# Reordering the front half: key/value weight column sums moved to ScalarE, with V/skip rows, edge-count groups and key/value tiles interleaved differently

A Trainium2 kernel in raw Bass, reviewed for correctness before it was run.

## The reference

~~~python
import numpy as np
import jax
import jax.numpy as jnp
def _softmax(x, axis=-1):
    return jax.nn.softmax(x, axis=axis)
def _gelu(x):
    return jax.nn.gelu(x, approximate=True)
def _silu(x):
    return jax.nn.silu(x)
def _sigmoid(x):
    return jax.nn.sigmoid(x)
def _layernorm(x, axis=-1, eps=1e-05):
    m = jnp.mean(x, axis=axis, keepdims=True)
    v = jnp.var(x, axis=axis, keepdims=True)
    return (x - m) / jnp.sqrt(v + eps)
def _scatter_add(tgt, idx, src, axis=0):
    return tgt.at[idx].add(src)
def _segment_sum(src, seg, n):
    return jax.ops.segment_sum(src, seg, n)
kernel_name = 'mk_gps_d1_gnn_r32_c95ee0'
def setup_inputs(seed: int=0):
    np.random.seed(seed)
    _w = jnp.asarray
    def _rec_inputs():
        import jax
        import jax.numpy as jnp
        _gk = jax.random.key(seed)
        x = -8.776e-05 + 1 * jax.random.normal(jax.random.fold_in(_gk, 1), (625, 256), jnp.float32)
        src = jax.random.randint(jax.random.fold_in(_gk, 2), (20000,), 0, 625, jnp.int32)
        dst = jax.random.randint(jax.random.fold_in(_gk, 3), (20000,), 0, 625, jnp.int32)
        _o = jnp.argsort(dst, stable=True)
        src = src[_o]
        dst = dst[_o]
        return (x, src, dst)
    x, src, dst = _rec_inputs()
    def _L0_gnn_setup():
        import jax, jax.numpy as jnp
        import numpy as np
        N = 625
        E = 10000
        IN = 256
        H = 4
        C = 64
        D = H * C
        LN_EPS = 1e-05
        key = jax.random.key(seed)
        ks = jax.random.split(key, 8)
        w = lambda k, sh: jax.random.normal(k, sh, jnp.float32) * 0.05
        return {'x': jax.random.normal(ks[0], (N, IN), jnp.float32), 'edge_index': jax.random.randint(ks[1], (2, E), 0, N, dtype=jnp.int32), 'Wq': w(ks[2], (IN, D)), 'bq': jnp.zeros((D,), jnp.float32), 'Wk': w(ks[3], (IN, D)), 'bk': jnp.zeros((D,), jnp.float32), 'Wv': w(ks[4], (IN, D)), 'bv': jnp.zeros((D,), jnp.float32), 'Wskip': w(ks[5], (IN, D)), 'bskip': jnp.zeros((D,), jnp.float32), 'gamma': jnp.ones((D,), jnp.float32), 'beta_ln': jnp.zeros((D,), jnp.float32)}
    _L0_gnn_all = _L0_gnn_setup()
    _L0_gnn_in = {k: v for k, v in _L0_gnn_all.items() if k in ('Wq', 'bq', 'Wk', 'bk', 'Wv', 'bv', 'Wskip', 'bskip', 'gamma', 'beta_ln')}
    del _L0_gnn_all
    def _L0_mix_setup():
        import jax, jax.numpy as jnp
        import numpy as np
        HEADS, DIM_HEAD = (8, 64)
        EPS = 1e-05
        def instance_norm(t):
            mu = jnp.mean(t, axis=-1, keepdims=True)
            var = jnp.mean((t - mu) ** 2, axis=-1, keepdims=True)
            return (t - mu) * jax.lax.rsqrt(var + EPS)
        key = jax.random.key(seed)
        k1, k2, k3, k4 = jax.random.split(key, 4)
        B, N, D = (8, 256, 256)
        inner = HEADS * DIM_HEAD
        x = jax.random.normal(k1, (B, N, D), jnp.float32)
        w_qkv = jax.random.normal(k2, (3 * inner, D), jnp.float32) / np.sqrt(D).astype(np.float32)
        w_out = jax.random.normal(k3, (D, inner), jnp.float32) / np.sqrt(inner).astype(np.float32)
        b_out = 0.01 * jax.random.normal(k4, (D,), jnp.float32)
        return {'x': x, 'w_qkv': w_qkv, 'w_out': w_out, 'b_out': b_out}
    _L0_mix_all = _L0_mix_setup()
    _L0_mix_in = {k: v for k, v in _L0_mix_all.items() if k in ('w_qkv', 'w_out', 'b_out')}
    del _L0_mix_all
    def _L0_ffn_setup():
        import jax, jax.numpy as jnp
        import numpy as np
        B, T, C = (64, 384, 256)
        NH, NKV = (4, 2)
        HD = C // NH
        NREP = NH // NKV
        NE, TOPK = (8, 2)
        HID = int(8 / 3 * C)
        EPS_RMS = 1e-06
        def _rope_tables(t_len):
            inv_freq = 1.0 / 10000.0 ** (np.arange(0, HD, 2, dtype=np.float32) / HD)
            t = np.arange(t_len, dtype=np.float32)
            freqs = np.outer(t, inv_freq)
            emb = np.concatenate([freqs, freqs], axis=-1)
            return (jnp.asarray(np.cos(emb)), jnp.asarray(np.sin(emb)))
        def _rotate_half(x):
            h = x.shape[-1] // 2
            return jnp.concatenate([-x[..., h:], x[..., :h]], axis=-1)
        def _rmsnorm(v, w):
            return v * jax.lax.rsqrt(jnp.mean(v * v, axis=-1, keepdims=True) + EPS_RMS) * w
        key = jax.random.key(seed)
        ks = jax.random.split(key, 10)
        s = lambda k, shape: jax.random.normal(k, shape, jnp.float32) * 0.02
        return {'x': jax.random.normal(ks[0], (B, T, C), jnp.float32), 'ln1_w': jnp.ones((C,), jnp.float32), 'ln2_w': jnp.ones((C,), jnp.float32), 'wq': s(ks[1], (NH * HD, C)), 'wk': s(ks[2], (NKV * HD, C)), 'wv': s(ks[3], (NKV * HD, C)), 'wo': s(ks[4], (C, C)), 'router_w': s(ks[5], (NE, C)), 'w1': s(ks[6], (NE, HID, C)), 'w2': s(ks[7], (NE, C, HID)), 'w3': s(ks[8], (NE, HID, C))}
    _L0_ffn_all = _L0_ffn_setup()
    _L0_ffn_in = {k: v for k, v in _L0_ffn_all.items() if k in ('ln1_w', 'ln2_w', 'wq', 'wk', 'wv', 'wo', 'router_w', 'w1', 'w2', 'w3')}
    del _L0_ffn_all
    return {'x': x, 'src': src, 'dst': dst, 'L0_gnn_Wq': _L0_gnn_in['Wq'], 'L0_gnn_bq': _L0_gnn_in['bq'], 'L0_gnn_Wk': _L0_gnn_in['Wk'], 'L0_gnn_bk': _L0_gnn_in['bk'], 'L0_gnn_Wv': _L0_gnn_in['Wv'], 'L0_gnn_bv': _L0_gnn_in['bv'], 'L0_gnn_Wskip': _L0_gnn_in['Wskip'], 'L0_gnn_bskip': _L0_gnn_in['bskip'], 'L0_gnn_gamma': _L0_gnn_in['gamma'], 'L0_gnn_beta_ln': _L0_gnn_in['beta_ln'], 'L0_mix_w_qkv': _L0_mix_in['w_qkv'], 'L0_mix_w_out': _L0_mix_in['w_out'], 'L0_mix_b_out': _L0_mix_in['b_out'], 'L0_ffn_ln1_w': _L0_ffn_in['ln1_w'], 'L0_ffn_ln2_w': _L0_ffn_in['ln2_w'], 'L0_ffn_wq': _L0_ffn_in['wq'], 'L0_ffn_wk': _L0_ffn_in['wk'], 'L0_ffn_wv': _L0_ffn_in['wv'], 'L0_ffn_wo': _L0_ffn_in['wo'], 'L0_ffn_router_w': _L0_ffn_in['router_w'], 'L0_ffn_w1': _L0_ffn_in['w1'], 'L0_ffn_w2': _L0_ffn_in['w2'], 'L0_ffn_w3': _L0_ffn_in['w3']}
def reference(x, src, dst, L0_gnn_Wq, L0_gnn_bq, L0_gnn_Wk, L0_gnn_bk, L0_gnn_Wv, L0_gnn_bv, L0_gnn_Wskip, L0_gnn_bskip, L0_gnn_gamma, L0_gnn_beta_ln, L0_mix_w_qkv, L0_mix_w_out, L0_mix_b_out, L0_ffn_ln1_w, L0_ffn_ln2_w, L0_ffn_wq, L0_ffn_wk, L0_ffn_wv, L0_ffn_wo, L0_ffn_router_w, L0_ffn_w1, L0_ffn_w2, L0_ffn_w3):
    import jax
    import jax.numpy as jnp
    def _L0_gnn_ref(x, edge_index, Wq, bq, Wk, bk, Wv, bv, Wskip, bskip, gamma, beta_ln):
        import jax, jax.numpy as jnp
        import numpy as np
        N = 625
        E = 10000
        IN = 256
        H = 4
        C = 64
        D = H * C
        LN_EPS = 1e-05
        src = edge_index[0]
        dst = edge_index[1]
        q = (x @ Wq + bq).reshape(N, H, C)
        k = (x @ Wk + bk).reshape(N, H, C)
        v = (x @ Wv + bv).reshape(N, H, C)
        scale = 1.0 / jnp.sqrt(jnp.float32(C))
        alpha = jnp.einsum('ehc,ehc->eh', q[dst], k[src]) * scale
        m = jax.ops.segment_max(alpha, dst, num_segments=N)
        m = jnp.where(jnp.isfinite(m), m, 0.0)
        a = jnp.exp(alpha - m[dst])
        denom = jax.ops.segment_sum(a, dst, num_segments=N)
        a = a / (denom[dst] + 1e-16)
        msg = a[:, :, None] * v[src]
        agg = jax.ops.segment_sum(msg, dst, num_segments=N)
        out = agg.reshape(N, D) + (x @ Wskip + bskip)
        out = jax.nn.gelu(out, approximate=False)
        mu = jnp.mean(out, axis=-1, keepdims=True)
        var = jnp.var(out, axis=-1, keepdims=True)
        out = (out - mu) * jax.lax.rsqrt(var + LN_EPS) * gamma + beta_ln
        return out
    def _L0_mix_ref(x, w_qkv, w_out, b_out):
        import jax, jax.numpy as jnp
        import numpy as np
        HEADS, DIM_HEAD = (8, 64)
        EPS = 1e-05
        def instance_norm(t):
            mu = jnp.mean(t, axis=-1, keepdims=True)
            var = jnp.mean((t - mu) ** 2, axis=-1, keepdims=True)
            return (t - mu) * jax.lax.rsqrt(var + EPS)
        B, N, _ = x.shape
        H, Dh = (HEADS, DIM_HEAD)
        qkv = jnp.einsum('bnd,ed->bne', x, w_qkv)
        q, k, v = jnp.split(qkv, 3, axis=-1)
        def to_heads(t):
            return t.reshape(B, N, H, Dh).transpose(0, 2, 1, 3)
        q, k, v = (to_heads(q), to_heads(k), to_heads(v))
        k = instance_norm(k)
        v = instance_norm(v)
        dots = jnp.einsum('bhnd,bhne->bhde', k, v)
        out = jnp.einsum('bhnd,bhde->bhne', q, dots) / N
        out = out.transpose(0, 2, 1, 3).reshape(B, N, H * Dh)
        return jnp.einsum('bne,de->bnd', out, w_out) + b_out
    def _L0_ffn_ref(x, ln1_w, ln2_w, wq, wk, wv, wo, router_w, w1, w2, w3):
        import jax, jax.numpy as jnp
        import numpy as np
        B, T, C = (64, 384, 256)
        NH, NKV = (4, 2)
        HD = C // NH
        NREP = NH // NKV
        NE, TOPK = (8, 2)
        HID = int(8 / 3 * C)
        EPS_RMS = 1e-06
        def _rope_tables(t_len):
            inv_freq = 1.0 / 10000.0 ** (np.arange(0, HD, 2, dtype=np.float32) / HD)
            t = np.arange(t_len, dtype=np.float32)
            freqs = np.outer(t, inv_freq)
            emb = np.concatenate([freqs, freqs], axis=-1)
            return (jnp.asarray(np.cos(emb)), jnp.asarray(np.sin(emb)))
        def _rotate_half(x):
            h = x.shape[-1] // 2
            return jnp.concatenate([-x[..., h:], x[..., :h]], axis=-1)
        def _rmsnorm(v, w):
            return v * jax.lax.rsqrt(jnp.mean(v * v, axis=-1, keepdims=True) + EPS_RMS) * w
        Bx, Tx, Cx = x.shape
        h = _rmsnorm(x, ln1_w)
        q = (h @ wq.T).reshape(Bx, Tx, NH, HD).transpose(0, 2, 1, 3)
        k = (h @ wk.T).reshape(Bx, Tx, NKV, HD).transpose(0, 2, 1, 3)
        v = (h @ wv.T).reshape(Bx, Tx, NKV, HD).transpose(0, 2, 1, 3)
        cos, sin = _rope_tables(Tx)
        cos, sin = (cos[None, None], sin[None, None])
        q = q * cos + _rotate_half(q) * sin
        k = k * cos + _rotate_half(k) * sin
        k = jnp.repeat(k, NREP, axis=1)
        v = jnp.repeat(v, NREP, axis=1)
        scores = jnp.einsum('bhtd,bhsd->bhts', q, k) / jnp.sqrt(jnp.float32(HD))
        causal = jnp.tril(jnp.ones((Tx, Tx), dtype=bool))
        scores = jnp.where(causal[None, None], scores, jnp.float32(-1e+30))
        att = jax.nn.softmax(scores, axis=-1)
        y = jnp.einsum('bhts,bhsd->bhtd', att, v).transpose(0, 2, 1, 3).reshape(Bx, Tx, Cx)
        x = x + y @ wo.T
        flat = _rmsnorm(x, ln2_w).reshape(-1, Cx)
        probs = jax.nn.softmax(flat @ router_w.T, axis=-1)
        tp, ti = jax.lax.top_k(probs, TOPK)
        tp = tp / (jnp.sum(tp, axis=-1, keepdims=True) + 1e-09)
        weights = jnp.sum(tp[..., None] * jax.nn.one_hot(ti, NE, dtype=flat.dtype), axis=1)
        out = jnp.zeros_like(flat)
        for e in range(NE):
            hh = jax.nn.silu(flat @ w1[e].T) * (flat @ w3[e].T)
            out = out + weights[:, e:e + 1] * (hh @ w2[e].T)
        return x + out.reshape(Bx, Tx, Cx)
    edge_index = jnp.stack([src, dst])
    xn = _layernorm(x, axis=-1)
    x = x + _L0_gnn_ref(xn, edge_index, L0_gnn_Wq, L0_gnn_bq, L0_gnn_Wk, L0_gnn_bk, L0_gnn_Wv, L0_gnn_bv, L0_gnn_Wskip, L0_gnn_bskip, L0_gnn_gamma, L0_gnn_beta_ln) + _L0_mix_ref(xn[None], L0_mix_w_qkv, L0_mix_w_out, L0_mix_b_out)[0]
    x = x + _L0_ffn_ref(_layernorm(x, axis=-1)[None], L0_ffn_ln1_w, L0_ffn_ln2_w, L0_ffn_wq, L0_ffn_wk, L0_ffn_wv, L0_ffn_wo, L0_ffn_router_w, L0_ffn_w1, L0_ffn_w2, L0_ffn_w3)[0]
    return x
_drawn_inputs = setup_inputs
def setup_inputs(seed=0):
    import zlib
    import numpy as np
    out = dict(_drawn_inputs(seed))
    spreads = {'L0_gnn_bq': (0.0, 0.669),
     'L0_gnn_bk': (0.0, 0.8),
     'L0_gnn_bv': (0.0, 0.1),
     'L0_gnn_bskip': (0.0, 0.1),
     'L0_gnn_gamma': (1.0, 0.2),
     'L0_gnn_beta_ln': (0.0, 0.1),
     'L0_ffn_ln1_w': (1.0, 0.6),
     'L0_ffn_ln2_w': (1.0, 0.6)}
    factors = {'L0_mix_b_out': 8.0,
     'L0_ffn_wq': 8.0,
     'L0_ffn_wk': 8.0,
     'L0_ffn_wv': 7.956,
     'L0_ffn_wo': 7.466,
     'L0_ffn_router_w': 7.517,
     'L0_ffn_w1': 6.689,
     'L0_ffn_w2': 6.638,
     'L0_ffn_w3': 6.624}
    for name, (base, spread) in spreads.items():
        noise = np.random.default_rng([zlib.crc32(name.encode()), seed]).standard_normal(out[name].shape)
        drawn = base * np.exp(spread * noise) if base else spread * noise
        out[name] = jnp.asarray(drawn.astype(out[name].dtype))
    for name, factor in factors.items():
        out[name] = (out[name] * factor).astype(out[name].dtype)
    return out
~~~

## The kernel before

This version passed the check below.

Parts that the change does not touch are left out, as marked.

~~~python
import numpy as np
import concourse.bass as bass
from concourse import mybir
from contextlib import ExitStack
fp32 = mybir.dt.float32
bf16 = mybir.dt.bfloat16
fp16 = mybir.dt.float16
i32 = mybir.dt.int32
u32 = mybir.dt.uint32
ALU = mybir.AluOpType
ACT = mybir.ActivationFunctionType
AX = mybir.AxisListType
N, D = 625, 256
NT, TP = 5, 125
KC = D // 128
H, C = 4, 64
EDGES = 20000
ET = EDGES // TP
EG = 5
NG = ET // EG
SLOTS = 4
MH = 8
MI = MH * C
NE, HID = 8, 682
HH = HID // 2
HC = 3
HCW = (128, 128, HH - 256)
MAXB = 17
NB = MAXB + 1
CAP = 640
RW = D + 2
XROWS = NE * CAP + 128
EPS = 1e-5
EPS_RMS = 1e-6
BIG = 1e30
def build(nc, x, edge_groups, edge_src, edge_dst, w_gnn, b_gnn_qk, b_gnn_vs, w_mix_kv, w_mix_q,
          w_mix_out, rows, w_ffn_qkv, w_ffn_o, ln1_col, w_router, w13, w2, c_f32, c_bf16, c_iota,
          c_rope, c_row, c_pad, out):
    xg = nc.dram_tensor("xg_scratch", (XROWS, RW), fp32, kind="Internal").ap()
    acc = nc.dram_tensor("acc_scratch", (N + 128, D), fp32, kind="Internal").ap()
    ctx = ExitStack()
    with ctx:
        def sb(name, shape, dt=fp32):
            return ctx.enter_context(nc.sbuf_tensor(name, shape, dt))
        def sem(name):
            return ctx.enter_context(nc.semaphore(name))
# ... lines 47 to 50 left out
        wgnn = w2_flat[:, 5120:7168].rearrange("p (k n) -> p k n", k=KC)
        wkv = w2_flat[:, 7168:9216].rearrange("p (k n) -> p k n", k=KC)
        wmq = w2_flat[:, 9216:10240].rearrange("p (e n) -> p e n", e=4)
        wmo = w2_flat[:, 10240:11264].rearrange("p (e n) -> p e n", e=4)
        M1 = w2_flat[:, 11264:12288].rearrange("p (e n) -> p e n", e=4)
        NLATE = 5
        late_flat = W13[:, NE - NLATE:NE, :, :].rearrange("p e k n -> p (e k n)")
        VS = late_flat[0:TP, 0:2560].rearrange("p (i n) -> p i n", i=NT)
        gqkT = late_flat[:, 2560:5060].rearrange("p (m n) -> p m n", m=4)
        edge_mask = late_flat[:, 5060:6624].bitcast(bf16)[0:TP, 0:3125].rearrange("p (i n) -> p i n", i=NT)
        X = late_flat[0:TP, 6624:7904].rearrange("p (i n) -> p i n", i=NT)
        cnt = late_flat[0:TP, 7904:11029].rearrange("p (i n) -> p i n", i=NT)
        edgesg = late_flat[0:NG, 7904:7904 + EG * TP].bitcast(i32)
        dbd = late_flat[:, 11029:11541].rearrange("p (e n) -> p e n", e=4)
        bvs = late_flat[0:TP, 11541:12053]
        M2 = late_flat[:, 12053:12565].rearrange("p (k n) -> p k n", k=KC)
        pad = late_flat[:, 12565:12565 + RW]
        rowv = late_flat[0:TP, 12823:13591].rearrange("p (k n) -> p k n", k=3)
        gamma, beta, bout = (rowv[:, k, :] for k in range(3))
        CM = sb("CM", [128, 4352])
        AT = CM[0:TP, 0:1250].rearrange("p (u j n) -> p u j n", u=2, j=NT)
        rope = CM[0:TP, 1250:1890].rearrange("p (k i c) -> p k i c", k=2, i=NT)
        yat = CM[0:TP, 1890:2402].rearrange("p (u n) -> p u n", u=2)
        yT = CM[:, 2402:2902].rearrange("p (u k n) -> p u k n", u=2, k=KC)
        wqkv = CM[:, 2902:3926].rearrange("p (k n) -> p k n", k=KC)
        zero16 = CM[:, 3926:4182].bitcast(fp16)
        xblk = CM[:, 0:2 * RW].rearrange("p (u n) -> p u n", u=2)
        xTb = CM[:, 516:1028].rearrange("p (u k n) -> p u k n", u=2, k=KC)
        gb = CM[:, 1028:1028 + 4 * HH].rearrange("p (u j n) -> p u j n", u=2, j=2)
        hTb = CM[:, 2392:2392 + 768].rearrange("p (j k n) -> p j k n", j=2, k=HC)
        sl = CM[:, 3160:3160 + 2 * HH].rearrange("p (j n) -> p j n", j=2)
        NEARLY = 3
        ring = W13[:, 0:NEARLY, :, :].rearrange("p e k n -> p (e k n)")[0:TP, 0:SLOTS * EG * 384].bitcast(fp16)
        ring = ring.rearrange("p (s k n) -> p s k n", s=SLOTS, k=EG)
        QKV_MEM = sb("QKV_MEM", [128, 3140])
        QKT = QKV_MEM[:, 0:1875].rearrange("p (m n) -> p m n", m=3)
        Vc = QKV_MEM[0:TP, 1875:1875 + 640].rearrange("p (i n) -> p i n", i=NT)
        qkr = QKV_MEM[0:TP, 2515:2515 + 384]
        yb = QKV_MEM[:, 0:512].rearrange("p (u n) -> p u n", u=2)
        ER = sb("ER", [128, 1888])
        E = ER[0:TP, 0:1875].rearrange("p (s n) -> p s n", s=3)
        dstf = ER[0:TP, 0:160]
        srcf = ER[0:TP, 160:320]
        dstrel = ER[0:TP, 320:1120].rearrange("p (b t) -> p b t", b=NT)
        dsti = ER[0:TP, 1120:1280].bitcast(i32)
        srci = ER[0:TP, 1280:1440].bitcast(i32)
        iota16 = ER[0:TP, 1440:1756].bitcast(fp16)[:, 0:N]
        xnT = sb("xnT", [128, KC, N])
# ... lines 99 to 108 left out
        cf = sb("cf", [128, 128 + 160])
        ident = cf[:, 0:128]
        iota8 = cf[0:TP, 128:136]
        thr = cf[0:TP, 136:141]
# ... lines 113 to 123 left out
        rstd = sb("rstd", [TP, 2 * NT])
        wmean = sb("wmean", [128, 32])
        ss = sb("ss", [TP, NT, 16])
        ssp = sb("ssp", [TP, NT, 8])
        rkv = sb("rkv", [TP, NT, 8])
        gmm = sb("gmm", [NG, 2])
        crow = sb("crow", [1, 512])
        rr = sb("rr", [1, 920])
# ... lines 132 to 143 left out
        ps = ctx.enter_context(nc.psum_tensor("ps", [128, 8, 512], fp32))
        def flat(b, n=1024):
            return ps[:, b:b + (n + 511) // 512, :].rearrange("p b n -> p (b n)")[:, 0:n]
        ld_x, ld_ident, ld_groups, ld_const, ld_edges, ld_gnn, ld_mix, ld_ffn, ld_rows = (
            sem(n) for n in ("ld_x", "ld_ident", "ld_groups", "ld_const", "ld_edges", "ld_gnn", "ld_mix", "ld_ffn", "ld_rows"))
        ld_w, ld_late, xg_emptied = sem("ld_w"), sem("ld_late"), sem("xg_emptied")
# ... lines 150 to 191 left out
        MIX_OUT = (9, 11, 13, 15, 17)
        FT_BANK = (5, 5, 7, 0, 2)
        LG_BANK = (5, 5, 1, 1, 3)
# ... lines 195 to 198 left out
        PARTS = ((0, 3), (3, NT))
        HALVES = ((0, 313), (313, 625))
        @block.sync
        def _(sp):
# ... lines 203 to 205 left out
            sp.dma_start(crow[:, :], c_row).then_inc(ld_groups, 16)
            sp.dma_start(dsti, edge_dst).then_inc(ld_edges, 16)
            sp.dma_start(srci, edge_src).then_inc(ld_edges, 16)
            sp.dma_start(iota16, c_iota.partition_broadcast(TP)).then_inc(ld_edges, 16)
            sp.dma_start(wgnn, w_gnn).then_inc(ld_gnn, 16)
            sp.dma_start(bqk[:, :], b_gnn_qk).then_inc(ld_gnn, 16)
            sp.dma_start(bvs, b_gnn_vs.partition_broadcast(TP)).then_inc(ld_gnn, 16)
            sp.dma_start(wkv, w_mix_kv).then_inc(ld_mix, 16)
            sp.dma_start(wmq, w_mix_q).then_inc(ld_mix, 16)
            sp.dma_start(wmo, w_mix_out).then_inc(ld_mix, 16)
            sp.dma_start(rowv, rows[0:3, :].partition_broadcast(TP)).then_inc(ld_rows, 16)
            sp.dma_start(ln2, rows[3, :].partition_broadcast(TP)).then_inc(ld_rows, 16)
# ... lines 218 to 266 left out
            sp.wait_ge(out_stored, 16)
        @block.gpsimd
        def _(pool):
            steps = [0]
            def link(ins):
                steps[0] += 1
                ins.then_inc(link_pool, 1)
                pool.wait_ge(link_pool, steps[0])
            nc.gpsimd.memset(powm[:, :], -0.5).then_inc(consts_set, 1)
            nc.gpsimd.memset(zero16, 0.0).then_inc(consts_set, 1)
            nc.gpsimd.memset(dbd, 0.0).then_inc(consts_set, 1)
            nc.gpsimd.memset(warm[:, 0:1], 0.0).then_inc(consts_set, 1)
            pool.wait_ge(consts_set, 4)
            pool.wait_ge(var1, 1)
            nc.gpsimd.tensor_tensor(rstd[:, 0:NT], v_eps[:, 0:NT], powm[:, 0:NT], ALU.pow).then_inc(rstd1, 1)
            pool.wait_ge(ld_gnn, 48)
            nc.gpsimd.tensor_scalar(bqk[:, 0:2], bqk[:, 0:2], -1.0 / 8.0, 0.0, ALU.mult, ALU.add).then_inc(bq_scaled, 1)
            pool.wait_ge(wmean_done, 1)
            wk3 = wkv.rearrange("p k (h c) -> p (k h) c", c=C)
            nc.gpsimd.tensor_tensor(wk3, wk3, wmean[:, :].unsqueeze(2).to_broadcast([128, 32, C]),
                                    ALU.subtract).then_inc(wkv_centred, 1)
            for i in range(NT):
                pool.wait_ge(vs_copied, i + 1)
                nc.gpsimd.tensor_tensor(VS[:, i, :], VS[:, i, :], bvs, ALU.add).then_inc(vs_done, 1)
            pool.wait_ge(ld_rows, 32)
            pool.wait_ge(ld_x, 16)
            link(nc.gpsimd.tensor_tensor(beta, beta, bout, ALU.add))
            for i in range(NT):
                nc.gpsimd.tensor_tensor(x1[:, i, :], X[:, i, :], beta, ALU.add).then_inc(xb_done, 1)
            def mask(i):
                pool.wait_ge(cnt_done, 2 * i + 2)
                nc.gpsimd.tensor_scalar(edge_mask[:, i, :], cnt[:, i, :], 0.0, BIG, ALU.is_equal,
                                        ALU.mult).then_inc(mask_done, 1)
            for i in range(NT - 1):
                mask(i)
            pool.wait_ge(sq_done, NT)
            link(nc.gpsimd.tensor_scalar(ss[:, :, :], ss[:, :, :], 1.0 / C, EPS, ALU.mult, ALU.add))
            link(nc.gpsimd.tensor_tensor(ssp[:, :, :], ss[:, :, 0:8], ss[:, :, 8:16], ALU.mult))
            link(nc.gpsimd.tensor_tensor(rkv[:, :, :].rearrange("p i h -> p (i h)"),
                                         ssp[:, :, :].rearrange("p i h -> p (i h)"), powm[:, 0:40], ALU.pow))
            for i in range(NT):
                kk = kvc[0:TP, i, 0:512].rearrange("p (h c) -> p h c", c=C)
                nc.gpsimd.tensor_tensor(kk, kk, rkv[:, i, :].unsqueeze(2).to_broadcast([TP, MH, C]),
                                        ALU.mult).then_inc(kv_normed, 1)
            mask(NT - 1)
            both = [t[:, :].rearrange("p (k i) -> p k i", k=2) for t in (rstd, v_eps, powm[:, 0:2 * NT])]
            for g, (a, b) in enumerate(PARTS):
                pool.wait_ge(varg, g + 1)
                nc.gpsimd.tensor_tensor(rstd[:, a:b], v_eps[:, a:b], powm[:, a:b], ALU.pow).then_inc(rstdg, 1)
                pool.wait_ge(var2, g + 1)
                r, v, m = (t[:, :, a:b] for t in both)
                nc.gpsimd.tensor_tensor(r, v, m, ALU.pow).then_inc(r2, 1)
            def scatter(i):
                pool.wait_ge(slot_done, i + 1)
                pool.wait_ge(weights_done, i + 1)
                pool.wait_ge(xg_emptied, 16)
                for k in range(2):
                    nc.gpsimd.indirect_dma_start(
                        xg, bass.IndirectOffsetOnAxis(rti[:, 40 + 2 * i + k:41 + 2 * i + k], 0),
                        rowbuf[:, i % 2, k, :], None).then_inc(scattered[i % 2], 16)
            for i in range(NT):
                pool.wait_ge(ms3, i + 1)
                nc.gpsimd.tensor_tensor(rstd[:, i:i + 1], v_eps[:, i:i + 1], powm[:, i:i + 1], ALU.pow).then_inc(r3, 1)
                if i:
                    scatter(i - 1)
                if i < NT - 1:
                    nc.gpsimd.tensor_tensor(x1[:, i, :], x1[:, i, :], xn[:, i, :], ALU.add).then_inc(res_done, 1)
            scatter(NT - 1)
            nc.gpsimd.tensor_tensor(x1[:, NT - 1, :], x1[:, NT - 1, :], xn[:, NT - 1, :], ALU.add).then_inc(res_done, 1)
            pool.wait_ge(blk_done, 1)
            iters = pool.value_load(blki[0:1, 2 * NB:2 * NB + 1], min_val=1, max_val=(MAXB - 1) // 2)
            pool.wait_ge(acc_stored, 16 * NT)
            pool.wait_ge(acc_emptied, 16)
            def add_rows(u):
                pool.sem_inc(y_seen, 1)
                return nc.gpsimd.indirect_dma_start(
                    acc, bass.IndirectOffsetOnAxis(slot_id[:, u:u + 1], 0), yb[:, u, :], None,
                    compute_op=ALU.add)
            with pool.Fori(0, iters) as m:
# ... lines 346 to 353 left out
        def _(act):
# ... lines 355 to 359 left out
            for j in range(8):
                m, (a, b) = j // 2, HALVES[j % 2]
                act.wait_ge(qk_ps, j + 1)
                nc.scalar.activation(gqkT[:, m, a:b], ps[:, 2 + j % 4, 0:b - a], ACT.Identity,
                                     bias=bqk[:, m:m + 1], scale=-0.125 if m < 2 else 1.0).then_inc(qk_done, 1)
            def cnt_copy(b):
                act.wait_ge(cnt_ps, b + 1)
                if b == 0:
                    act.wait_ge(range_done, 1)
                nc.scalar.copy(cnt[:, b, 0:512], ps[0:TP, 0, :]).then_inc(cnt_done, 1)
                nc.scalar.copy(cnt[:, b, 512:N], ps[0:TP, 1, 0:N - 512]).then_inc(cnt_done, 1)
            def kv_copy(i):
                kv = flat(2 + 2 * (i % 2))[0:TP, :]
                act.wait_ge(kv_ps, i + 1)
                nc.scalar.copy(kvc[0:TP, i, :], kv).then_inc(kv_copied, 1)
                act.wait_ge(kv_copied, i + 1)
                for g in range(2 * MH):
                    ins = nc.scalar.activation(kv[:, C * g:C * (g + 1)], kv[:, C * g:C * (g + 1)], ACT.Square,
                                               accum_out=ss[:, i, g:g + 1])
                ins.then_inc(sq_done, 1)
            cnt_copy(0)
            for i in range(NT):
                act.wait_ge(vs_ps, i + 1)
                nc.scalar.copy(VS[:, i, :], ps[0:TP, 6 + i % 2, :]).then_inc(vs_copied, 1)
            cnt_copy(1)
            kv_copy(0)
            kv_copy(1)
            cnt_copy(2)
            kv_copy(2)
            kv_copy(3)
            cnt_copy(3)
            kv_copy(4)
            cnt_copy(4)
            def gnn_AT(n):
                act.wait_ge(AT_ps, n + 1)
                if n >= 2:
                    act.wait_ge(AV_done, n - 1)
                nc.scalar.copy(AT[:, n % 2, :, :],
                               flat(4)[0:TP, 0:640].rearrange("p (j n) -> p j n", j=NT)[:, :, 0:TP]).then_inc(AT_done, 1)
            def gelu(a, b):
                act.wait_ge(agg_done, b)
                nc.scalar.activation(VS[:, a:b, D:512], VS[:, a:b, D:512], ACT.Gelu).then_inc(gelu_done, 1)
            for n in range(20):
                act.wait_ge(S_used, n + 1)
                nc.scalar.activation(E[:, n % 3, :], E[:, n % 3, :], ACT.Exp,
                                     bias=mn[:, n:n + 1], scale=-1.0).then_inc(exp_done, 1)
                if n >= 2:
# ... lines 407 to 431 left out
            for i in range(*PARTS[0]):
                hT_rows(i)
            act.wait_ge(consts_set, 4)
            nc.scalar.activation(warm[:, 1:2], warm[:, 0:1], ACT.Exp)
            for i in range(NT):
# ... lines 437 to 459 left out
            def router_exp(i):
                act.wait_ge(rmax_done, i + 1)
                nc.scalar.activation(R(i, 16, 8), R(i, 8, 8), ACT.Exp, bias=R(i, 52, 1),
                                     accum_out=R(i, 53, 1)).then_inc(rexp_done, 1)
            for n in range(20):
                i = n // 4
# ... lines 466 to 469 left out
                nc.scalar.activation(E[:, n % 3, 0:w], flat(2 * (n % 2))[0:TP, 0:w], ACT.Exp,
                                     bias=mn2[:, n:n + 1], scale=1.0,
                                     accum_out=den2[:, n:n + 1]).then_inc(exp2_done, 1)
                if n >= 2:
                    ffn_ET(n - 2)
# ... lines 475 to 508 left out
                    silu(s, 0)
                    xT_copy(s + 1, 1 - u)
                    hT_copy(s - 1, 0)
                    hT_copy(s - 1, 1)
                    silu(s, 1)
            for j in range(2):
                hT_copy(2 * iters, j)
        @block.tensor
        def _(pe):
            def two_transposes(bank, rows, src_parts=TP):
                for k in range(KC):
                    ins = nc.tensor.transpose(ps[:, bank, 128 * k:128 * k + src_parts],
                                              rows[:, 128 * k:128 * (k + 1)], ident[0:src_parts, 0:src_parts])
                return ins
            pe.wait_ge(ld_ident, 16)
            for i in range(NT):
                pe.wait_ge(xn_done, i + 1)
                if i >= 2:
                    pe.wait_ge(xnT_done, i - 1)
                two_transposes(i % 2, xn[:, i, :]).then_inc(xnT_ps, 1)
            pe.wait_ge(gmm_done, 1)
            for k in range(2):
                ins = nc.tensor.matmul(ps[0:1, 7, NG * k:NG * (k + 1)], gmm[:, k:k + 1], ident[0:NG, 0:NG],
                                       start=True, stop=True)
            ins.then_inc(gmm_ps, 1)
            pe.wait_ge(ld_gnn, 48)
            pe.wait_ge(xnT_done, NT)
            for j in range(8):
                m, (a, b) = j // 2, HALVES[j % 2]
                if j >= 4:
                    pe.wait_ge(qk_done, j - 3)
                for k in range(KC):
                    ins = nc.tensor.matmul(ps[:, 2 + j % 4, 0:b - a], wgnn[:, k, 128 * m:128 * (m + 1)],
                                           xnT[:, k, a:b], start=(k == 0), stop=(k == KC - 1))
                ins.then_inc(qk_ps, 1)
            seq = pe.alloc_register("pe_groups")
            slot = pe.alloc_register("pe_slot")
            pe.reg_mov(seq, 0)
            pe.reg_mov(slot, 0)
            big, small = ps[:, 0, :], ps[:, 1, 0:N - 512]
            def zeros(start):
                nc.tensor.matmul(big, zero16[:, 0:128], zero16, start=start, stop=not start)
                return nc.tensor.matmul(small, zero16[:, 0:128], zero16[:, 0:N - 512], start=start, stop=not start)
            def count(b):
                first = pe.value_load(rangei[0:1, 0, b:b + 1], min_val=0, max_val=NG - 1)
                last = pe.value_load(rangei[0:1, 1, b:b + 1], min_val=1, max_val=NG)
                if b:
                    pe.wait_ge(cnt_done, 2 * b)
                zeros(True)
                with pe.Fori(first, last):
                    done = pe.snap(seq, min_val=0, max_val=NT * NG)
                    r = ring[:, bass.ds(pe.snap(slot, min_val=0, max_val=SLOTS - 1), 1), :, :].rearrange("p a k n -> p (a k) n")
                    pe.wait_ge(oh_built, done + 1)
                    for k in range(EG):
                        nc.tensor.matmul(big, r[:, k, 640:768], r[:, k, 0:512], start=False, stop=False)
                        ins = nc.tensor.matmul(small, r[:, k, 640:768], r[:, k, 512:N], start=False, stop=False)
                    ins.then_inc(oh_used, 1)
                    pe.reg_add(seq, seq, 1)
                    pe.reg_add(slot, slot, 1)
                    pe.reg_mod(slot, slot, SLOTS)
                zeros(False).then_inc(cnt_ps, 1)
            def mix_kv(i):
                if i >= 2:
                    pe.wait_ge(sq_done, i - 1)
                for j in range(2):
                    for k in range(KC):
                        ins = nc.tensor.matmul(ps[0:TP, 2 + 2 * (i % 2) + j, :], xnT[:, k, i * TP:(i + 1) * TP],
                                               wkv[:, k, 512 * j:512 * (j + 1)], start=(k == 0), stop=(k == KC - 1))
                ins.then_inc(kv_ps, 1)
            pe.wait_ge(range_done, 1)
            pe.wait_ge(consts_set, 4)
            count(0)
            for i in range(NT):
                if i >= 2:
                    pe.wait_ge(vs_copied, i - 1)
                for k in range(KC):
                    ins = nc.tensor.matmul(ps[0:TP, 6 + i % 2, :], xnT[:, k, i * TP:(i + 1) * TP],
                                           wgnn[:, k, 512:1024], start=(k == 0), stop=(k == KC - 1))
                ins.then_inc(vs_ps, 1)
            count(1)
            pe.wait_ge(ld_mix, 48)
            pe.wait_ge(wkv_centred, 1)
            pe.wait_ge(qk_done, 8)
            mix_kv(0)
            mix_kv(1)
            count(2)
            mix_kv(2)
            mix_kv(3)
            count(3)
            mix_kv(4)
            count(4)
            pe.wait_ge(cnt_done, 2 * NT)
            pe.wait_ge(sq_done, NT)
            pe.wait_ge(vs_done, NT)
            def mix_dots():
                pe.wait_ge(kv_normed, NT)
                for p in range(4):
                    for i in range(NT):
                        ins = nc.tensor.matmul(ps[:, 7, 128 * p:128 * (p + 1)],
                                               kvc[0:TP, i, 512 + 128 * p:512 + 128 * (p + 1)],
                                               kvc[0:TP, i, 128 * p:128 * (p + 1)], start=(i == 0), stop=(i == NT - 1))
                ins.then_inc(dots_ps, 1)
            def mix_M1(half):
                if half:
                    pe.wait_ge(M1_done, 1)
                else:
                    pe.wait_ge(dbd_done, 1)
                for p in (2 * half, 2 * half + 1):
                    ins = nc.tensor.matmul(ps[:, 7, 256 * (p % 2):256 * (p % 2) + 256], dbd[:, p, :],
                                           wmo[:, p, :], start=True, stop=True)
                ins.then_inc(M1_ps, 1)
            def mix_M2():
# ... lines 621 to 644 left out
            def gnn_T(n):
# ... lines 646 to 648 left out
                for j in range(NT):
                    ins = nc.tensor.transpose(flat(4)[0:TP, 128 * j:128 * j + TP], E[:, n % 3, TP * j:TP * (j + 1)],
                                              ident[0:TP, 0:TP])
                ins.then_inc(AT_ps, 1)
            for n in range(20):
# ... lines 654 to 657 left out
                for a, b in ((0, 512), (512, N)):
                    ins = nc.tensor.matmul(flat(2 * (n % 2))[0:TP, a:b], gqkT[r:r + 64, h // 2, i * TP:(i + 1) * TP],
                                           gqkT[r:r + 64, 2 + h // 2, a:b], start=True, stop=True)
                ins.then_inc(S_ps, 1)
                if n >= 2:
# ... lines 663 to 778 left out
            for n in range(20):
# ... lines 780 to 784 left out
                S = flat(2 * (n % 2))[0:TP, :]
# ... lines 786 to 841 left out
            def gT(s, u):
                for j in range(2):
                    pe.wait_ge(g_done, 2 * s + j + 1)
                    for c in range(HC):
                        ins = nc.tensor.transpose(ps[0:HCW[c], 4 + j, 128 * c:128 * (c + 1)],
                                                  gb[:, u, j, 128 * c:128 * c + HCW[c]], ident)
                    ins.then_inc(gT_ps, 1)
            def down(s, e):
# ... lines 850 to 864 left out
            pe.wait_ge(ld_late, 16 * (4 * NE + NLATE))
            nc.tensor.matmul(ps[:, 4, :], zero16[:, 0:128], zero16, start=True, stop=True)
            nc.tensor.matmul(ps[:, 5, :], zero16[:, 0:128], zero16, start=True, stop=True)
            iters = pe.value_load(blki[0:1, 2 * NB:2 * NB + 1], min_val=1, max_val=(MAXB - 1) // 2)
            pe.wait_ge(xblk_ld[0], 16)
# ... lines 870 to 890 left out
        def _(dve):
# ... lines 892 to 896 left out
            def stats(src):
                for i in range(NT):
                    ins = nc.vector.bn_stats(st[:, i, :], src[:, i, :])
                link(ins)
                for i in range(NT):
                    ins = nc.vector.bn_aggr(mv[:, i, :], st[:, i, :])
                link(ins)
                return nc.vector.tensor_scalar(v_eps[:, 0:NT], mv[:, :, 1], EPS, None, ALU.add)
            dve.wait_ge(ld_x, 16)
            stats(X).then_inc(var1, 1)
            dve.wait_ge(ld_groups, 32)
            nc.vector.tensor_reduce(gmm[:, 0:1], edgesg, AX.X, ALU.min)
            nc.vector.tensor_reduce(gmm[:, 1:2], edgesg, AX.X, ALU.max).then_inc(gmm_done, 1)
            dve.wait_ge(rstd1, 1)
            for i in range(NT):
                nc.vector.tensor_scalar(xn[:, i, :], X[:, i, :], mv[:, i, 0:1], rstd[:, i:i + 1],
                                        ALU.subtract, ALU.mult).then_inc(xn_done, 1)
            dve.wait_ge(gmm_ps, 1)
            g = rr[:, 0:2 * NG].rearrange("p (k g) -> p k g", k=2)
            link(nc.vector.tensor_copy(rr[:, 0:2 * NG], ps[0:1, 7, 0:2 * NG]))
            bg = NT * NG
            r1 = rr[:, 80:80 + bg].rearrange("p (b g) -> p b g", b=NT)
            r2_ = rr[:, 280:280 + bg].rearrange("p (b g) -> p b g", b=NT)
            lo = crow[:, 0:bg].rearrange("p (b g) -> p b g", b=NT)
            hi = crow[:, 200:200 + bg].rearrange("p (b g) -> p b g", b=NT)
            up = crow[:, 400:400 + NG].unsqueeze(1).to_broadcast([1, NT, NG])
            down_ = crow[:, 440:440 + NG].unsqueeze(1).to_broadcast([1, NT, NG])
            nc.vector.tensor_tensor(r1, hi, g[:, 0:1, :].to_broadcast([1, NT, NG]), ALU.is_ge)
            link(nc.vector.tensor_tensor(r2_, lo, g[:, 1:2, :].to_broadcast([1, NT, NG]), ALU.is_le))
            link(nc.vector.tensor_tensor(r1, r1, r2_, ALU.mult))
            r3_ = rr[:, 480:480 + bg].rearrange("p (b g) -> p b g", b=NT)
            nc.vector.tensor_tensor(r2_, r1, down_, ALU.mult)
            link(nc.vector.tensor_tensor(r3_, r1, up, ALU.mult))
            nc.vector.tensor_reduce(rr[:, 700:705], r2_, AX.X, ALU.max)
            link(nc.vector.tensor_reduce(rr[:, 705:710], r3_, AX.X, ALU.max))
            link(nc.vector.tensor_scalar(rr[:, 710:715], rr[:, 700:705], -1.0, float(NG), ALU.mult, ALU.add))
            link(nc.vector.tensor_scalar(rr[:, 710:715], rr[:, 710:715], float(NG - 1), None, ALU.min))
            link(nc.vector.tensor_scalar(rr[:, 715:720], rr[:, 710:715], 1.0, None, ALU.add))
            link(nc.vector.tensor_tensor(rr[:, 715:720], rr[:, 715:720], rr[:, 705:710], ALU.max))
            nc.vector.tensor_copy(rangei[:, :, :].rearrange("p k b -> p (k b)"), rr[:, 710:720]).then_inc(range_done, 1)
            dve.wait_ge(range_done, 1)
            dve.wait_ge(ld_edges, 48)
            nc.vector.tensor_copy(srcf, srci)
            link(nc.vector.tensor_copy(dstf, dsti))
            for b in range(NT):
                ins = nc.vector.tensor_scalar(dstrel[:, b, :], dstf, float(TP * b), None, ALU.subtract)
            link(ins)
            seq = dve.alloc_register("dve_groups")
            slot = dve.alloc_register("dve_slot")
            dve.reg_mov(seq, 0)
            dve.reg_mov(slot, 0)
            dve.sem_inc(oh_used, SLOTS)
            for b in range(NT):
                first = dve.value_load(rangei[0:1, 0, b:b + 1], min_val=0, max_val=NG - 1)
                last = dve.value_load(rangei[0:1, 1, b:b + 1], min_val=1, max_val=NG)
                with dve.Fori(first, last) as gi:
                    done = dve.snap(seq, min_val=0, max_val=NT * NG)
                    r = ring[:, bass.ds(dve.snap(slot, min_val=0, max_val=SLOTS - 1), 1), :, :].rearrange("p a k n -> p (a k) n")
                    dve.wait_ge(oh_used, done + 1)
                    nc.vector.tensor_tensor(r[:, :, 640:768], iota16[:, 0:128].unsqueeze(1).to_broadcast([TP, EG, 128]),
                                            dstrel[:, b, bass.ds(EG * gi, EG)].unsqueeze(2).to_broadcast([TP, EG, 128]),
                                            ALU.is_equal)
                    for k in range(EG):
                        ins = nc.vector.tensor_scalar(r[:, k, 0:N], iota16, srcf[:, bass.ds(EG * gi + k, 1)], None,
                                                      ALU.is_equal)
                    ins.then_inc(oh_built, 1)
                    dve.reg_add(seq, seq, 1)
                    dve.reg_add(slot, slot, 1)
                    dve.reg_mod(slot, slot, SLOTS)
                if b == 0:
                    dve.wait_ge(ld_mix, 48)
                    link(nc.vector.tensor_reduce(wmean[:, :], wkv.rearrange("p k (h c) -> p (k h) c", c=C), AX.X, ALU.add))
                    nc.vector.tensor_scalar(wmean[:, :], wmean[:, :], 1.0 / C, None, ALU.mult).then_inc(wmean_done, 1)
            dve.wait_ge(cnt_done, 2 * NT)
            def mix_dbd():
                dve.wait_ge(dots_ps, 1)
                dve.wait_ge(consts_set, 4)
                for r in (0, 64):
                    ins = nc.vector.tensor_scalar(dbd[r:r + 64, :, r:r + 64],
                                                  ps[r:r + 64, 7, :].rearrange("p (e n) -> p e n", e=4)[:, :, r:r + 64],
                                                  1.0 / N, None, ALU.mult)
                ins.then_inc(dbd_done, 1)
            def mix_add(i):
                dve.wait_ge(mix_ps, i + 1)
                dve.wait_ge(xb_done, i + 1)
                nc.vector.tensor_tensor(x1[:, i, :], ps[0:TP, 7, 0:256], x1[:, i, :], ALU.add).then_inc(mix_used, 1)
            def gnn_weigh(n):
                dve.wait_ge(exp_done, n + 1)
                nc.vector.tensor_tensor_reduce(out=E[:, n % 3, :], in0=E[:, n % 3, :], in1=cnt[:, n // 4, :], scale=1.0,
                                               scalar=0.0, op0=ALU.mult, op1=ALU.add,
                                               accum_out=den[:, n:n + 1]).then_inc(A_done, 1)
            def gnn_out(i):
                dve.wait_ge(A_done, 4 * i + 4)
                link(nc.vector.tensor_scalar(rd[:, :], den[:, 4 * i:4 * i + 4], 1e-16, None, ALU.add))
                link(nc.vector.reciprocal(rd[:, :], rd[:, :]))
                dve.wait_ge(AV_done, 4 * i + 4)
# ... lines 993 to 1004 left out
            def post_stats(g):
                a, b = PARTS[g]
                dve.wait_ge(gelu_done, g + 1)
                row_stats(a, b, VS[:, :, D:512])
                nc.vector.tensor_scalar(v_eps[:, a:b], mv[:, a:b, 1], EPS, None, ALU.add).then_inc(varg, 1)
            def post_norm(a, b):
                dve.wait_ge(mix_used, b)
                dve.wait_ge(rstdg, 1 if b <= PARTS[0][1] else 2)
                for i in range(a, b):
                    ins = nc.vector.scalar_tensor_tensor(out=hrow[:, i, :], in0=VS[:, i, D:512], scalar=mv[:, i, 0:1],
                                                         in1=gamma, op0=ALU.subtract, op1=ALU.mult)
                link(ins)
                for i in range(a, b):
# ... lines 1018 to 1020 left out
                row_stats(a, b, x1)
                nc.vector.tensor_scalar(v_eps[:, a:b], mv[:, a:b, 1], EPS, None, ALU.add)
                ins = nc.vector.tensor_scalar(v_eps[:, NT + a:NT + b], mv[:, a:b, 1], 1.0 + EPS_RMS, EPS * EPS_RMS,
                                              ALU.mult, ALU.add)
                if b in (PARTS[0][1], PARTS[1][1]):
                    ins.then_inc(var2, 1)
            def post_rows(g):
                dve.wait_ge(r2, g + 1)
                for i in range(*PARTS[g]):
                    nc.vector.tensor_scalar(hrow[:, i, :], x1[:, i, :], mv[:, i, 0:1], rstd[:, NT + i:NT + i + 1],
                                            ALU.subtract, ALU.mult).then_inc(h_done, 1)
            def post_residual(g):
                for i in range(*PARTS[g]):
                    nc.vector.tensor_scalar(xn[:, i, :], x1[:, i, :], mv[:, i, 0:1], rstd[:, i:i + 1], ALU.subtract,
                                            ALU.mult)
            for n in range(20):
# ... lines 1037 to 1041 left out
                nc.vector.tensor_tensor_reduce(out=E[:, n % 3, :], in0=flat(2 * (n % 2))[0:TP, 0:N],
                                               in1=edge_mask[:, i, :], scale=1.0, scalar=3e38, op0=ALU.add, op1=ALU.min,
                                               accum_out=mn[:, n:n + 1]).then_inc(S_used, 1)
                if n:
                    gnn_weigh(n - 1)
# ... lines 1047 to 1096 left out
            def ffn_x2(i):
# ... lines 1098 to 1100 left out
                link(nc.vector.tensor_tensor_reduce(out=rt[:, 400:656], in0=xn[:, i, :], in1=xn[:, i, :], scale=1.0 / D,
                                                    scalar=0.0, op0=ALU.mult, op1=ALU.add, accum_out=rt[:, 30 + i:31 + i]))
                nc.vector.tensor_scalar(v_eps[:, i:i + 1], rt[:, 30 + i:31 + i], EPS_RMS, None, ALU.add).then_inc(ms3, 1)
            def flat_rows(i):
                if i >= 2:
# ... lines 1106 to 1114 left out
            def top2(i):
# ... lines 1116 to 1118 left out
                link(nc.vector.max(out=R(i, 8, 8), in_=R(i, 0, 8)))
                nc.vector.tensor_scalar(R(i, 52, 1), R(i, 8, 1), -1.0, None, ALU.mult).then_inc(rmax_done, 1)
                link(nc.vector.max_index(out=rti[:, 8 * i:8 * i + 8], in_max=R(i, 8, 8), in_values=R(i, 0, 8)))
                link(nc.vector.tensor_copy(R(i, 24, 2), rti[:, 8 * i:8 * i + 2]))
# ... lines 1123 to 1143 left out
            for n in range(20):
                i = n // 4
                dve.wait_ge(S2_ps, n + 1)
                nc.vector.tensor_reduce(mn2[:, n:n + 1], flat(2 * (n % 2))[0:TP, 0:TP * (i + 1)], AX.X, ALU.max,
                                        negate=True).then_inc(max2_done, 1)
                if n % 4 == 2 and n >= 6:
                    ffn_y(i - 1)
# ... lines 1151 to 1292 left out
def kernel(**inputs):
# ... lines 1294 to 1297 left out
    args = [nc.dram_tensor(k, v.shape, mybir.dt.from_np(v.dtype), kind="ExternalInput").ap() for k, v in arrays.items()]
    args.append(nc.dram_tensor("out", (N, D), fp32, kind="ExternalOutput").ap())
# ... lines 1300 to 1303 left out
~~~

## The change

The column sums of `wkv` that centre the key and value weights leave VectorE, which is busy building one-hots for the edge counts. ScalarE now forms them with 32 `ACT.Copy` activations and `accum_out`, and GpSimd applies the `1/C` before it subtracts. The group-range matmuls move ahead of the x transposes, the edge index conversion fills VectorE's wait for them, and the V/skip and key/value tiles are spread between the five count loops so that TensorE and ScalarE have work while one-hots are built.

~~~diff
--- before.py
+++ after.py
@@ -71,8 +71,9 @@
         AT = CM[0:TP, 0:1250].rearrange("p (u j n) -> p u j n", u=2, j=NT)
         rope = CM[0:TP, 1250:1890].rearrange("p (k i c) -> p k i c", k=2, i=NT)
         yat = CM[0:TP, 1890:2402].rearrange("p (u n) -> p u n", u=2)
         yT = CM[:, 2402:2902].rearrange("p (u k n) -> p u k n", u=2, k=KC)
+        act_junk = CM[:, 0:KC * 2 * MH * C].rearrange("p (g c) -> p g c", c=C)
         wqkv = CM[:, 2902:3926].rearrange("p (k n) -> p k n", k=KC)
         zero16 = CM[:, 3926:4182].bitcast(fp16)
         xblk = CM[:, 0:2 * RW].rearrange("p (u n) -> p u n", u=2)
         xTb = CM[:, 516:1028].rearrange("p (u k n) -> p u k n", u=2, k=KC)
@@ -281,8 +282,9 @@
             nc.gpsimd.tensor_tensor(rstd[:, 0:NT], v_eps[:, 0:NT], powm[:, 0:NT], ALU.pow).then_inc(rstd1, 1)
             pool.wait_ge(ld_gnn, 48)
             nc.gpsimd.tensor_scalar(bqk[:, 0:2], bqk[:, 0:2], -1.0 / 8.0, 0.0, ALU.mult, ALU.add).then_inc(bq_scaled, 1)
             pool.wait_ge(wmean_done, 1)
+            link(nc.gpsimd.tensor_scalar(wmean[:, :], wmean[:, :], 1.0 / C, 0.0, ALU.mult, ALU.add))
             wk3 = wkv.rearrange("p k (h c) -> p (k h) c", c=C)
             nc.gpsimd.tensor_tensor(wk3, wk3, wmean[:, :].unsqueeze(2).to_broadcast([128, 32, C]),
                                     ALU.subtract).then_inc(wkv_centred, 1)
             for i in range(NT):
@@ -376,20 +378,29 @@
                 for g in range(2 * MH):
                     ins = nc.scalar.activation(kv[:, C * g:C * (g + 1)], kv[:, C * g:C * (g + 1)], ACT.Square,
                                                accum_out=ss[:, i, g:g + 1])
                 ins.then_inc(sq_done, 1)
-            cnt_copy(0)
-            for i in range(NT):
+            def vs_copy(i):
                 act.wait_ge(vs_ps, i + 1)
                 nc.scalar.copy(VS[:, i, :], ps[0:TP, 6 + i % 2, :]).then_inc(vs_copied, 1)
+            vs_copy(0)
+            vs_copy(1)
+            act.wait_ge(ld_mix, 48)
+            wk3 = wkv.rearrange("p k (h c) -> p (k h) c", c=C)
+            for g in range(KC * 2 * MH):
+                ins = nc.scalar.activation(act_junk[:, g % 4, :], wk3[:, g, :], ACT.Copy, accum_out=wmean[:, g:g + 1])
+            ins.then_inc(wmean_done, 1)
+            cnt_copy(0)
+            for i in range(2, NT):
+                vs_copy(i)
+            kv_copy(0)
             cnt_copy(1)
-            kv_copy(0)
             kv_copy(1)
+            kv_copy(2)
             cnt_copy(2)
-            kv_copy(2)
             kv_copy(3)
+            kv_copy(4)
             cnt_copy(3)
-            kv_copy(4)
             cnt_copy(4)
             def gnn_AT(n):
                 act.wait_ge(AT_ps, n + 1)
                 if n >= 2:
@@ -520,18 +531,18 @@
                     ins = nc.tensor.transpose(ps[:, bank, 128 * k:128 * k + src_parts],
                                               rows[:, 128 * k:128 * (k + 1)], ident[0:src_parts, 0:src_parts])
                 return ins
             pe.wait_ge(ld_ident, 16)
+            pe.wait_ge(gmm_done, 1)
+            for k in range(2):
+                ins = nc.tensor.matmul(ps[0:1, 7, NG * k:NG * (k + 1)], gmm[:, k:k + 1], ident[0:NG, 0:NG],
+                                       start=True, stop=True)
+            ins.then_inc(gmm_ps, 1)
             for i in range(NT):
                 pe.wait_ge(xn_done, i + 1)
                 if i >= 2:
                     pe.wait_ge(xnT_done, i - 1)
                 two_transposes(i % 2, xn[:, i, :]).then_inc(xnT_ps, 1)
-            pe.wait_ge(gmm_done, 1)
-            for k in range(2):
-                ins = nc.tensor.matmul(ps[0:1, 7, NG * k:NG * (k + 1)], gmm[:, k:k + 1], ident[0:NG, 0:NG],
-                                       start=True, stop=True)
-            ins.then_inc(gmm_ps, 1)
             pe.wait_ge(ld_gnn, 48)
             pe.wait_ge(xnT_done, NT)
             for j in range(8):
                 m, (a, b) = j // 2, HALVES[j % 2]
@@ -574,29 +585,33 @@
                     for k in range(KC):
                         ins = nc.tensor.matmul(ps[0:TP, 2 + 2 * (i % 2) + j, :], xnT[:, k, i * TP:(i + 1) * TP],
                                                wkv[:, k, 512 * j:512 * (j + 1)], start=(k == 0), stop=(k == KC - 1))
                 ins.then_inc(kv_ps, 1)
-            pe.wait_ge(range_done, 1)
-            pe.wait_ge(consts_set, 4)
-            count(0)
-            for i in range(NT):
+            def vs_rows(i):
                 if i >= 2:
                     pe.wait_ge(vs_copied, i - 1)
                 for k in range(KC):
                     ins = nc.tensor.matmul(ps[0:TP, 6 + i % 2, :], xnT[:, k, i * TP:(i + 1) * TP],
                                            wgnn[:, k, 512:1024], start=(k == 0), stop=(k == KC - 1))
                 ins.then_inc(vs_ps, 1)
-            count(1)
-            pe.wait_ge(ld_mix, 48)
+            pe.wait_ge(range_done, 1)
+            pe.wait_ge(consts_set, 4)
+            vs_rows(0)
+            vs_rows(1)
+            count(0)
+            for i in range(2, NT):
+                vs_rows(i)
             pe.wait_ge(wkv_centred, 1)
             pe.wait_ge(qk_done, 8)
             mix_kv(0)
+            count(1)
             mix_kv(1)
+            mix_kv(2)
             count(2)
-            mix_kv(2)
             mix_kv(3)
+            mix_kv(4)
             count(3)
-            mix_kv(4)
+            pe.wait_ge(ld_mix, 48)
             count(4)
             pe.wait_ge(cnt_done, 2 * NT)
             pe.wait_ge(sq_done, NT)
             pe.wait_ge(vs_done, NT)
@@ -910,8 +925,14 @@
             dve.wait_ge(rstd1, 1)
             for i in range(NT):
                 nc.vector.tensor_scalar(xn[:, i, :], X[:, i, :], mv[:, i, 0:1], rstd[:, i:i + 1],
                                         ALU.subtract, ALU.mult).then_inc(xn_done, 1)
+            dve.wait_ge(ld_edges, 48)
+            nc.vector.tensor_copy(srcf, srci)
+            link(nc.vector.tensor_copy(dstf, dsti))
+            for b in range(NT):
+                ins = nc.vector.tensor_scalar(dstrel[:, b, :], dstf, float(TP * b), None, ALU.subtract)
+            link(ins)
             dve.wait_ge(gmm_ps, 1)
             g = rr[:, 0:2 * NG].rearrange("p (k g) -> p k g", k=2)
             link(nc.vector.tensor_copy(rr[:, 0:2 * NG], ps[0:1, 7, 0:2 * NG]))
             bg = NT * NG
@@ -934,14 +955,8 @@
             link(nc.vector.tensor_scalar(rr[:, 715:720], rr[:, 710:715], 1.0, None, ALU.add))
             link(nc.vector.tensor_tensor(rr[:, 715:720], rr[:, 715:720], rr[:, 705:710], ALU.max))
             nc.vector.tensor_copy(rangei[:, :, :].rearrange("p k b -> p (k b)"), rr[:, 710:720]).then_inc(range_done, 1)
             dve.wait_ge(range_done, 1)
-            dve.wait_ge(ld_edges, 48)
-            nc.vector.tensor_copy(srcf, srci)
-            link(nc.vector.tensor_copy(dstf, dsti))
-            for b in range(NT):
-                ins = nc.vector.tensor_scalar(dstrel[:, b, :], dstf, float(TP * b), None, ALU.subtract)
-            link(ins)
             seq = dve.alloc_register("dve_groups")
             slot = dve.alloc_register("dve_slot")
             dve.reg_mov(seq, 0)
             dve.reg_mov(slot, 0)
@@ -962,12 +977,8 @@
                     ins.then_inc(oh_built, 1)
                     dve.reg_add(seq, seq, 1)
                     dve.reg_add(slot, slot, 1)
                     dve.reg_mod(slot, slot, SLOTS)
-                if b == 0:
-                    dve.wait_ge(ld_mix, 48)
-                    link(nc.vector.tensor_reduce(wmean[:, :], wkv.rearrange("p k (h c) -> p (k h) c", c=C), AX.X, ALU.add))
-                    nc.vector.tensor_scalar(wmean[:, :], wmean[:, :], 1.0 / C, None, ALU.mult).then_inc(wmean_done, 1)
             dve.wait_ge(cnt_done, 2 * NT)
             def mix_dbd():
                 dve.wait_ge(dots_ps, 1)
                 dve.wait_ge(consts_set, 4)
~~~

## The check

The check is the build for the chip, then a run in the instruction-level simulator with its race detector on. The run must end, and the outputs must be finite and agree with the reference within bounds. The ways it can end:

A. it passes
B. a data race: two accesses to the same memory (SBUF, PSUM or DRAM) that nothing orders, a PSUM bank conflict among them
C. a semaphore race: a wait that different increments can meet, or an increment or clear that is not ordered with a wait and can change what the wait sees
D. deadlock or hang: instructions wait on each other for ever, whether the build finds the cycle, the simulator stops, or the run times out
E. NaN or inf turns up in an output or on the way
F. wrong values: finite, but they differ from the reference by more than the check allows
G. a read of memory that was never written or still holds another tile's data, or an access out of bounds
H. the build refuses the kernel: no space, an operand or instruction that the hardware rules do not allow, or a check of the builder such as low-precision accumulation
I. the chip stops the program with an error

## The review, before the run

**Scratch `act_junk` (least trusted).** The view spans `CM[:, 0:2048]` and so crosses `AT`, `rope` and part of `yat`. The index is `g % 4`, so only columns 0:256 are written.
- `rope` starts at 1250, so a DMA load of it cannot collide.
- `AT` at 0:1250 does overlap. Its first write waits on `AT_ps`. PE reaches that point only after `wkv_centred`, which follows `wmean_done` on the last activation, so the two are ordered.
- `xblk` comes much later, behind the same chain.
- Activation g+4 rewrites the slot of g with no wait between them. Both writes are on ScalarE, a strict FIFO, and nobody reads the scratch. A detector that demands a semaphore for same-engine write-after-write would object. The old code does wait on `kv_copied` before overwriting what ScalarE itself just read, so this doubt stays partly open.

**`wmean`.** The 32 accumulator columns are distinct, and KC·2·MH = 32 fills the tile. GpSimd waits on `wmean_done`, scales in place under `link`, then reads. The extra link step moves `steps` and the semaphore together. `accum_out` overwrites, as the existing `ss` use assumes. The sum is over 64 fp32 values, so numerics are unchanged.

**`wkv`.** ScalarE waits `ld_mix` 48 before reading. GpSimd rewrites it after `wmean_done`, and PE reads it after `wkv_centred`. PE's own `ld_mix` wait now comes after the `mix_kv` calls, but the chain covers the load. `wmo` and `wmq` are used after PE's wait.

**PSUM.**
- Bank 7 holds the gmm result, then `vs_rows(1)`. PE waits `range_done` first, which follows VectorE's linked copy out of bank 7.
- Banks 6 and 7: `vs_rows(i)` for i≥2 waits `vs_copied` ≥ i−1.
- Banks 0 and 1: `count(0)` follows `xnT_done` = 5, and `count(b)` waits `cnt_done` ≥ 2b.
- Banks 2 to 5: `mix_kv(0)` follows `qk_done` 8. `mix_kv(2)`, `(3)` and `(4)` wait `sq_done` 1, 2 and 3. No open accumulation group shares a bank with another.

**Deadlock.**
- PE order: vs0, vs1, count0, vs2 to vs4, kv0, count1, kv1, kv2, count2, kv3, kv4, count3, count4.
- ScalarE order: vs0, vs1, sums, cnt0, vs2 to vs4, kv0, cnt1, kv1, kv2, cnt2, kv3, kv4, cnt3, cnt4. The two match item for item.
- count1 needs `cnt_done` 2 from cnt0, count2 needs 4 from cnt1, count3 needs 6 from cnt2, and count4 needs 8 from cnt3. Each copy comes before its waiter.
- `kv2` needs `sq_done` 1, and ScalarE runs kv0 before it.
- GpSimd before `wmean_done` needs only `var1` and `ld_gnn`. The sums need `vs_ps` 2 and `ld_mix`, neither of which depends on `wkv_centred`.
- `gmm_done` precedes `xn_done` on VectorE, so PE's earlier wait on it is safe.
- The ring keeps one order of b on both sides, so `oh_built` and `oh_used` counts are unchanged.

**Edge index preparation.** `ld_edges` 48 is still waited before `srci` and `dsti` are read. The `dstf` copy is linked before `dstrel`, and the last `dstrel` op is linked before the ring uses it. `E` aliases `ER` only later. `edgesg` shares space with `cnt`, and `cnt_copy(0)` still waits `range_done`.

**Build.** The view's shape divides, and `Copy` with default bias and an accumulator uses the ordinary activation path. The GpSimd `tensor_scalar` has the same form as the one on `bqk`.

Every cross-engine dependency is closed. What remains is the unsynchronised reuse of four scratch slots on one in-order engine.

A 0.57, B 0.32, C 0.02, D 0.03, E 0.01, F 0.02, G 0.01, H 0.02, I 0.00.
Forecast: A.

## The result

The version failed with a data race.

~~~text
RaceCondition: Single-core race (core 0)
WRITE(CM) without proper synchronization with prior op WRITE(CM) which is Activation instruction #16, but this WRITE is only synchronized with Activation instructions through #9.
Prior Instruction I-448 : ACT Activation wait:S[ld_mix]>=48 out=[dt.float32@CM_set:[[4352, 128], [1, 64]], dt.float32@wmean_set:[[32, 128], [1, 1]]] in=[dt.float32@W2_set+7168:[[12288, 128], [1, 64]], 0, 1, 0] func=ActivationFunctionType.Copy 
Current Instruction I-452 : ACT Activation out=[dt.float32@CM_set:[[4352, 128], [1, 64]], dt.float32@wmean_set+4:[[32, 128], [1, 1]]] in=[dt.float32@W2_set+7424:[[12288, 128], [1, 64]], 0, 1, 0] func=ActivationFunctionType.Copy 
~~~

## The repair

A later version passed the same check. Against the failing version:

~~~diff
--- before.py
+++ after.py
@@ -66,19 +66,18 @@
         M2 = late_flat[:, 12053:12565].rearrange("p (k n) -> p k n", k=KC)
         pad = late_flat[:, 12565:12565 + RW]
         rowv = late_flat[0:TP, 12823:13591].rearrange("p (k n) -> p k n", k=3)
         gamma, beta, bout = (rowv[:, k, :] for k in range(3))
         CM = sb("CM", [128, 4352])
         AT = CM[0:TP, 0:1250].rearrange("p (u j n) -> p u j n", u=2, j=NT)
         rope = CM[0:TP, 1250:1890].rearrange("p (k i c) -> p k i c", k=2, i=NT)
         yat = CM[0:TP, 1890:2402].rearrange("p (u n) -> p u n", u=2)
         yT = CM[:, 2402:2902].rearrange("p (u k n) -> p u k n", u=2, k=KC)
-        act_junk = CM[:, 0:KC * 2 * MH * C].rearrange("p (g c) -> p g c", c=C)
         wqkv = CM[:, 2902:3926].rearrange("p (k n) -> p k n", k=KC)
         zero16 = CM[:, 3926:4182].bitcast(fp16)
         xblk = CM[:, 0:2 * RW].rearrange("p (u n) -> p u n", u=2)
         xTb = CM[:, 516:1028].rearrange("p (u k n) -> p u k n", u=2, k=KC)
         gb = CM[:, 1028:1028 + 4 * HH].rearrange("p (u j n) -> p u j n", u=2, j=2)
         hTb = CM[:, 2392:2392 + 768].rearrange("p (j k n) -> p j k n", j=2, k=HC)
         sl = CM[:, 3160:3160 + 2 * HH].rearrange("p (j n) -> p j n", j=2)
         NEARLY = 3
         ring = W13[:, 0:NEARLY, :, :].rearrange("p e k n -> p (e k n)")[0:TP, 0:SLOTS * EG * 384].bitcast(fp16)
@@ -381,19 +380,19 @@
                 ins.then_inc(sq_done, 1)
             def vs_copy(i):
                 act.wait_ge(vs_ps, i + 1)
                 nc.scalar.copy(VS[:, i, :], ps[0:TP, 6 + i % 2, :]).then_inc(vs_copied, 1)
             vs_copy(0)
             vs_copy(1)
             act.wait_ge(ld_mix, 48)
             wk3 = wkv.rearrange("p k (h c) -> p (k h) c", c=C)
             for g in range(KC * 2 * MH):
-                ins = nc.scalar.activation(act_junk[:, g % 4, :], wk3[:, g, :], ACT.Copy, accum_out=wmean[:, g:g + 1])
+                ins = nc.scalar.activation(wk3[:, g, :], wk3[:, g, :], ACT.Copy, accum_out=wmean[:, g:g + 1])
             ins.then_inc(wmean_done, 1)
             cnt_copy(0)
             for i in range(2, NT):
                 vs_copy(i)
             kv_copy(0)
             cnt_copy(1)
             kv_copy(1)
             kv_copy(2)
             cnt_copy(2)
~~~

## Which parts matter

Each of these was run through the same check:

- only the part of the repair at lines 390 to 390 (from `ins = nc.scalar.activation(act_junk[:, g % 4, :], wk3[:, g, :], ACT.Co`) of the failing version: passed the check

## Why

**The fault.** The new ScalarE loop sends its unwanted elementwise results to only four slots of a scratch view:

`ins = nc.scalar.activation(act_junk[:, g % 4, :], wk3[:, g, :], ACT.Copy, accum_out=wmean[:, g:g + 1])`

It runs for `g in range(KC * 2 * MH)`, which is 32 trips, so each slot of 64 columns of `CM` is written eight times. The only increment, `ins.then_inc(wmean_done, 1)`, follows the loop and belongs to the last trip. No wait stands inside the loop. Nothing the detector counts as synchronisation lies between trip g and trip g+4, although both write the same bytes.

**The message, counted out.** The prior instruction reads `W2_set+7168`. That is the first column of `wkv`, and its accumulator goes to column 0 of `wmean`, so it is trip g = 0. The current instruction reads `W2_set+7424`, which is 256 = 4 · 64 columns further, and its accumulator goes to `wmean_set+4`, so it is trip g = 4. Since 0 % 4 = 4 % 4 = 0, both have the output `CM_set:[[4352, 128], [1, 64]]`. This is the first repeat of a slot in the loop, a write after a write.

The prior write is ScalarE's instruction #16, while the waits seen so far prove completion only through #9. The waits just before the loop, on `vs_ps` and `ld_mix`, say nothing about the loop's own earlier trips. Which instruction #9 is depends partly on lines left out above.

**What the repair does.** The activation now writes in place: `nc.scalar.activation(wk3[:, g, :], wk3[:, g, :], ACT.Copy, accum_out=wmean[:, g:g + 1])`. Each trip has its own 64 columns of `wkv` as source and destination and its own column of `wmean`, so no two trips touch the same bytes. The pair that raced no longer exists, so this is a cure and not a hidden wait.

The values survive because the copy is fp32 to fp32 with scale 1 and bias 0. The order with the other engines is kept. GpSimd rewrites `wkv` only after `pool.wait_ge(wmean_done, 1)`, and PE reads it after `wkv_centred`. The loop starts after `act.wait_ge(ld_mix, 48)`, so the load has landed. The kernel already used this form in `kv_copy`, whose `ACT.Square` loop writes in place on distinct columns.

Deleting the definition of `act_junk` is tidying. The run with only the activation line changed passed with that definition still present, so that line alone decides.

**What has nothing to do with it.** The repair shown leaves the other parts of the change as they are: the moved group-range matmuls, the earlier edge conversion, the interleaving of `count`, `vs_rows` and `mix_kv`, and the `1/C` scaling on GpSimd. The passing run includes all of them.

**Not settled.** Indexing the scratch with `g` instead of `g % 4` would also separate the trips, but it would spread the writes over 2048 columns of `CM`, across `rope` and part of `yat`. The load of `rope` lies in lines left out, so that variant may bring its own conflict (not run). An increment on each trip with a semaphore wait before each reuse of a slot should also supply the order (not run).

## On a chip

By the code, wrong numbers are unlikely in this version: the raced scratch is never read, the sums go to distinct columns of `wmean`, and `AT`, which later uses those bytes, is written behind a chain that starts at `wmean_done`. The Trainium skill's page "VectorE: DVE Perf Modes" reports stale same-engine reads on trn2 without a semaphore, so a missing order could matter if an instruction soon after read the slot. Nothing was run on a chip.

## The review in hindsight

The review found the exact place, called it least trusted, and still chose A, with 0.32 on B. It wrote: "Activation g+4 rewrites the slot of g with no wait between them. Both writes are on ScalarE, a strict FIFO, and nobody reads the scratch." The first sentence was the fault.

The second gave two reasons for safety: queue order on one engine, and a scratch that nobody reads. The review then said itself that a detector that demands a semaphore for same-engine write-after-write would object, and left the doubt partly open. The data-race ending asks whether two accesses to the same memory are ordered, not whether the bytes are read.

The code argued against the first reason, and the review cited part of the evidence. `act.wait_ge(kv_copied, i + 1)` makes ScalarE wait for its own copy before it overwrites that PSUM area. The `link` helper on GpSimd increments a semaphore and then waits for it on the same engine. In a kernel that pays for such waits, a loop that reuses four slots over 32 trips with none should have been counted as unordered.

The closing lines named the unsynchronised reuse of the four slots as what remained, so the pair was not missed; it was given too little weight. The deadlock count, the PSUM banks and the chain through `wmean_done` were argued soundly, and the passing repair keeps all of them.

## What to carry to other kernels

When an instruction is wanted only for its accumulator, treat its elementwise output as a real write: find the first trip that reuses its bytes and the wait that orders it. Program order on one engine did not satisfy this race detector, even for two writes that nobody reads. Writing in place on columns that differ per trip removed the conflict between trips here without a semaphore; check then that the values stay the same, that the load has landed, and that every other access to those bytes is ordered with the loop.
